# A change to a kernel

A Trainium2 kernel in raw Bass. Each change is traced through the code before it is run; then its result is given, and at the end why.

## The inputs

From the reference program:

~~~python
kernel_name = 'mk_conv_seq_d2_conv_nchw128_r2_345388'
~~~

The reference program's inputs, by name, type and shape:

~~~text
x: float32 [8, 64, 64, 64]
L0_conv_gn_g: float32 [64]
L0_conv_gn_b: float32 [64]
L0_conv_ciw: float32 [64, 64]
L0_conv_cib: float32 [64]
L0_conv_pe: float32 [1000, 64]
L0_conv_ln1g: float32 [64]
L0_conv_ln1b: float32 [64]
L0_conv_wq: float32 [64, 64]
L0_conv_bq: float32 [64]
L0_conv_wk: float32 [64, 64]
L0_conv_bk: float32 [64]
L0_conv_wv: float32 [64, 64]
L0_conv_bv: float32 [64]
L0_conv_win: float32 [192, 64]
L0_conv_bin_: float32 [192]
L0_conv_wout: float32 [64, 64]
L0_conv_bout: float32 [64]
L0_conv_ln2g: float32 [64]
L0_conv_ln2b: float32 [64]
L0_conv_w1: float32 [128, 64]
L0_conv_b1: float32 [128]
L0_conv_w2: float32 [128, 64]
L0_conv_b2: float32 [128]
L0_conv_w3: float32 [64, 128]
L0_conv_b3: float32 [64]
L0_conv_cow: float32 [64, 64]
L0_conv_cob: float32 [64]
L1_conv_w1: float32 [64, 64, 3, 3]
L1_conv_b1: float32 [64]
L1_conv_w2: float32 [64, 64, 3, 3]
L1_conv_b2: float32 [64]
~~~

## The kernel

This version passes the check below. Parts that the changes do not touch are left out, as marked.

~~~python
import concourse.bass as bass
from concourse import mybir
from contextlib import ExitStack
B, C, HW = 8, 64, 64
HEADS = 8
HD = C // HEADS
HID = 2 * C
PIX = HW * HW
TILE = 2 * HW
TILES = PIX // TILE
PAIRS = B // 2
P = 2 * C
SLOTS = HW // 2 + 1
PADW = HW + 2
STEPS = 3
H_STEP = 1.0 / 3.0
TAPS = 3
POOL_I = 3
F32, F32R = mybir.dt.float32, mybir.dt.float32r
ALU, ACT, AX = mybir.AluOpType, mybir.ActivationFunctionType, mybir.AxisListType
K_ID, K_CEN, K_GRP, K_MEAN, K_END = 0, P, 2 * P, 3 * P, 3 * P + 2
def wait(eng, sem, n):
    if isinstance(n, int) and n <= 0:
        return
    eng.wait_ge(sem, n)
def setup_weights(nc, d, s, top):
    with ExitStack() as ctx:
        def sb(name, shape, dt=F32):
            return ctx.enter_context(nc.sbuf_tensor(name, shape, dt))
        def ps(name, shape):
            return ctx.enter_context(nc.psum_tensor(name, shape, F32))
        def sem(name):
            return ctx.enter_context(nc.semaphore(name))
# ... lines 34 to 74 left out
        ident, center = top["consts"][:, K_ID:K_ID + P], top["consts"][:, K_CEN:K_CEN + P]
# ... lines 76 to 99 left out
        at = {}
        block = ctx.enter_context(nc.Block())
        def x_pair(p):
            return d["x"][2 * p:2 * p + 2].rearrange("b c h w -> (b c) (h w)")
# ... lines 104 to 106 left out
            def link(ins, name=None):
                n[0] += 1
                ins.then_inc(dve_done, 1)
                dve.wait_ge(dve_done, n[0])
                if name:
                    at[name] = n[0]
# ... lines 113 to 128 left out
            link(dve.tensor_copy(top["cowT"][:, :], pt[1][:, C:2 * C]))
            for k in range(2):
                link(dve.tensor_copy(cowrep[:, k, :], pt[1][0:C, C:2 * C]), "cowT")
# ... lines 132 to 134 left out
            link(dve.tensor_copy(top["w2T"][:, :], pt[2][:, HID:2 * HID]), "w1raw")
# ... lines 136 to 151 left out
            link(dve.tensor_copy(top["w3T"][:, :], pt[1][:, 0:C]))
            dve.wait_ge(pe_done, 9)
            link(dve.tensor_tensor(top["cols"][:, 4:5], pt[2][:, 0:1], top["cols"][:, 4:5], ALU.add))
            link(dve.tensor_tensor(top["cols"][:, 2:3], pt[2][:, 8:9], top["cols"][:, 2:3], ALU.add))
            link(dve.tensor_scalar(top["cols"][:, 8:9], top["cols"][:, 7:8], H_STEP, None, ALU.mult), "small")
# ... lines 157 to 199 left out
        @block.sync
        def _(sp):
            for k, (dst, src) in enumerate(loads):
                if k % 2 == 0:
                    sp.dma_start(dst, src).then_inc(loaded, 16)
            for p in range(PAIRS):
                if p >= 2:
                    sp.wait_ge(dve_done, at[f"x{p - 2}"])
                sp.dma_start(xst[p % 2][:, :], x_pair(p)).then_inc(xin[p % 2], 16)
            sp.wait_ge(dve_done, at["beta"])
            sp.dma_start(top["wcat"][C:C + 1, :, :], beta[:, :]).then_inc(beta_moved, 16)
            sp.wait_ge(beta_moved, 16)
        @block.scalar
        def _(act):
            for k, (dst, src) in enumerate(loads):
                if k % 2 == 1:
                    act.dma_start(dst, src).then_inc(loaded, 16)
        @block.gpsimd
        def _(pool):
            pool.wait_ge(dve_done, at["gvar"])
            pool.tensor_tensor(ga[:, :], gvar[:, :], gexp[:, :], ALU.pow).then_inc(rs_ready, 1)
        @block.tensor
        def _(pe):
            def need(name):
                pe.wait_ge(dve_done, at[name])
            pe.wait_ge(loaded, all_loaded)
            for t in range(3):
                m = pe.transpose(pt[0][0:C, C * t:C * (t + 1)], win[:, t, :], ident[0:C, 0:C])
            m.then_inc(pe_done, 1)
            pe.transpose(pt[1][:, 0:C], wout2[:, :, :].rearrange("p a b -> p (a b)"), ident[0:C, 0:C])
            pe.transpose(pt[1][0:C, 2 * C:2 * C + B], pen[:, :], ident[0:B, 0:B])
            pe.transpose(pt[1][:, C:2 * C], cow2[:, :, :].rearrange("p a b -> p (a b)"),
                         ident[0:C, 0:C]).then_inc(pe_done, 1)
            pe.transpose(pt[2][:, 0:HID], w1n[:, :, :].rearrange("p a b -> p (a b)"), ident)
            pe.transpose(pt[2][:, HID:2 * HID], w2n[:, :, :].rearrange("p a b -> p (a b)"),
                         ident).then_inc(pe_done, 1)
            need("wiT")
            for t in range(3):
                m = pe.matmul(pt[3][0:C, C * t:C * (t + 1)], wqkv[:, t, :], wiT[:, t, :], start=True, stop=True)
            m.then_inc(pe_done, 1)
            need("rq")
            pe.matmul(pt[4][0:C, 0:3 * C], center[0:C, 0:C], rqg[:, :], start=True, stop=True).then_inc(pe_done, 1)
            pe.matmul(pt[5][:, 0:3 * C], reps[:, 0, :], rq[:, :], start=True, stop=False)
            for t in range(3):
                pe.matmul(pt[5][:, C * t:C * (t + 1)], reps[:, 1 + t, :], wiT[:, t, :], start=False, stop=False)
            pe.matmul(pt[5][:, 0:3 * C], ones1[:, :], binr[:, :], start=False, stop=True).then_inc(pe_done, 1)
            need("basis")
            pe.matmul(pt[0][0:C, 0:4 * C], ciw[:, :], basis[:, :], start=True, stop=True).then_inc(pe_done, 1)
            need("cowT")
            pe.matmul(pt[1][:, 0:C], w3n[:, :], top["cowT"][0:C, :], start=True, stop=True).then_inc(pe_done, 1)
            need("w1raw")
            pe.matmul(pt[2][:, 0:1], cowrep[:, :, :].rearrange("p a b -> p (a b)"), vec[:, B3:B3 + 1],
                      start=True, stop=True)
            pe.matmul(pt[2][:, 8:9], w1raw[0:C, :], vec[:, LN2B:LN2B + 1], start=True, stop=True)\
                .then_inc(pe_done, 1)
            for k in range(2):
                need(f"cw{k}")
                if k:
                    need("cwout0")
                for ky in range(TAPS):
                    for kx in range(TAPS):
                        m = pe.transpose(pt[3 + ky][:, C * kx:C * (kx + 1)],
                                         cw2[:, TAPS * ky + kx, :, :].rearrange("p a b -> p (a b)"), ident[0:C, 0:C])
                m.then_inc(pe_done, 1)
            need("means")
            pe.matmul(pt[6][:, 0:PAIRS], group, means[:, :], start=True, stop=True).then_inc(pe_done, 1)
            need("wvar")
            for k, src in enumerate((means, wvar)):
                for e in range(2):
                    m = pe.matmul(pt[7][0:C, B * k + PAIRS * e:B * k + PAIRS * (e + 1)], group[:, C * e:C * (e + 1)],
                                  src[:, :], start=True, stop=True)
            m.then_inc(pe_done, 1)
            need("gb")
            pe.matmul(pt[0][0:C, 0:B], wall[:, 0:C], gb[:, :], start=True, stop=True).then_inc(pe_done, 1)
            need("cvec")
            pe.matmul(pt[1][0:B, 0:4 * C], cvec[:, :], basis[:, :], start=True, stop=True).then_inc(pe_done, 1)
def attention_block(nc, d, top):
    with ExitStack() as ctx:
        def sb(name, shape, dt=F32):
            return ctx.enter_context(nc.sbuf_tensor(name, shape, dt))
        def ps(name, shape):
            return ctx.enter_context(nc.psum_tensor(name, shape, F32))
        def sem(name):
            return ctx.enter_context(nc.semaphore(name))
        N = PAIRS * TILE
        S = B * B * HEADS
        raw = [sb(f"raw{k}", [P, B, 4 * C]) for k in range(2)]
        qkv = [sb(f"qkv{k}", [P, B, 3 * C]) for k in range(2)]
        xr = [sb(f"xr{k}", [P, B, HW]) for k in range(2)]
        prod1 = sb("prod1", [P, HD, S])
        prod2 = sb("prod2", [P, B, B * C])
# ... lines 291 to 297 left out
        shifted = sb("shifted", [P, S])
        exps = sb("exps", [P, S])
        den = sb("den", [P, C])
        rden = sb("rden", [P, C])
        attn = sb("attn", [P, S])
        z = sb("z", [P, N])
        z1 = sb("z1", [P, N])
        cen2 = sb("cen2", [P, N])
        sq2 = sb("sq2", [P, N])
        tn2 = sb("tn2", [P, N])
        gel = [sb(f"gel{e}", [P, N]) for e in range(2)]
        gated = [sb(f"gated{e}", [P, N]) for e in range(2)]
        q_ps = [ps(f"q_ps{k}", [P, 2, 4 * C]) for k in range(2)]
        b2 = ps("b2", [P, 512])
        b3 = ps("b3", [P, 512])
        b4 = ps("b4", [P, 512])
        b5 = ps("b5", [P, 512])
        b6 = ps("b6", [P, 512])
        b7 = ps("b7", [P, 512])
        xt_in = [sem("xt_in0"), sem("xt_in1")]
        xr_in = [sem("xr_in0"), sem("xr_in1")]
        qkv_mm, scoresT_mm, scores_mm, av_mm = sem("qkv_mm"), sem("scoresT_mm"), sem("scores_mm"), sem("av_mm")
        z1_mm, cen2_mm, g_mm, var2_mm = sem("z1_mm"), sem("cen2_mm"), sem("g_mm"), sem("var2_mm")
        rstd2_mm, a_mm, out_mm = sem("rstd2_mm"), sem("a_mm"), sem("out_mm")
        raw_out, scoresT_out, z_out, z1_out = sem("raw_out"), sem("scoresT_out"), sem("z_out"), sem("z1_out")
        sq2_out, cen2_out, exp_out, gelu_out = sem("sq2_out"), sem("cen2_out"), sem("exp_out"), sem("gelu_out")
        stats_done, tiny_done, smax_done, shift_done = sem("stats_done"), sem("tiny_done"), sem("smax_done"), sem("shift_done")
        den_done, rden_done, qkv_done, p1_dve = sem("den_done"), sem("rden_done"), sem("qkv_done"), sem("p1_dve")
        p2_dve, tn2_done, gated_done, x_done = sem("p2_dve"), sem("tn2_done"), sem("gated_done"), sem("x_done")
        var2_done = sem("var2_done")
        rstd1_done, rstd2_done, attn_done = sem("rstd1_done"), sem("rstd2_done"), sem("attn_done")
        p1_pool, p2_pool = sem("p1_pool"), sem("p2_pool")
        ident, center = top["consts"][:, K_ID:K_ID + P], top["consts"][:, K_CEN:K_CEN + P]
        cmean = top["consts"][:, K_MEAN:K_MEAN + 2]
        cols = top["cols"]
        ND, NP = B - POOL_I, POOL_I
        x_flat = d["x"].rearrange("b c h w -> c b (h w)")
        x_rows = d["x"].rearrange("b c h w -> c b h w")
        xs = top["xs"]
        def p1_product(eng, k, i):
            v = qkv[k]
            q = v[:, i, 0:C].rearrange("p (e h) -> p e h", h=HEADS).unsqueeze(2).broadcast_to([P, HD, B, HEADS])
            kk = v[:, :, C:2 * C].rearrange("p j (e h) -> p e j h", h=HEADS)
            out = prod1[:, :, C * i:C * (i + 1)].rearrange("p e (j h) -> p e j h", h=HEADS)
            return eng.tensor_tensor(out, q, kk, ALU.mult)
        def p2_product(eng, k, j):
            a = attn[:, :].rearrange("p (i j h) -> p j i h", i=B, j=B)[:, j].unsqueeze(3).broadcast_to([P, B, HEADS, HD])
            v = qkv[k][:, j, 2 * C:3 * C].rearrange("p (h e) -> p h e", h=HEADS).unsqueeze(1).broadcast_to([P, B, HEADS, HD])
            out = prod2[:, j, :].rearrange("p (i h e) -> p i h e", i=B, h=HEADS)
            return eng.tensor_tensor(out, a, v, ALU.mult)
        def pe_qkv(pe, t, k, g):
            if g == 0:
                pe.wait_ge(xt_in[k], 16 * ((t - k) // 2 + 1) if isinstance(t, int) else (t - k) * 8 + 16)
            wait(pe, raw_out, 4 * t + g - 1)
            for e in range(2):
                m = pe.matmul(q_ps[g % 2][:, e, :], top["xt"][k][:, 2 * g + e, :], top["wcat"][:, 2 * g + e, :],
                              start=True, stop=True)
            m.then_inc(qkv_mm, 1)
        def pe_scores_t(pe, t):
            wait(pe, p1_dve, ND * (t + 1))
            wait(pe, p1_pool, NP * (t + 1))
            wait(pe, tn2_done, t - 1)
            for blk in range(4):
                for e in range(HD):
                    m = pe.matmul(b2[:, P * blk:P * (blk + 1)], prod1[:, e, P * blk:P * (blk + 1)], ident,
                                  start=(e == 0), stop=(e == HD - 1), is_transpose=True)
            m.then_inc(scoresT_mm, 1)
        def pe_scores(pe, t):
            wait(pe, scoresT_out, t + 1)
            wait(pe, shift_done, t)
            for blk in range(4):
                m = pe.transpose(b3[:, P * blk:P * (blk + 1)], scoresT[:, blk, :], ident)
            m.then_inc(scores_mm, 1)
        def pe_av(pe, t):
            wait(pe, p2_dve, ND * (t + 1))
            wait(pe, p2_pool, NP * (t + 1))
            wait(pe, gated_done, 2 * t - 1)
            for p in range(PAIRS):
                for j in range(B):
                    m = pe.matmul(b4[:, TILE * p:TILE * (p + 1)], prod2[:, j, P * p:P * (p + 1)], ident,
                                  start=(j == 0), stop=(j == B - 1), is_transpose=True)
            m.then_inc(av_mm, 1)
        def pe_z1(pe, t, k):
            wait(pe, z_out, t + 1)
            wait(pe, x_done, 4 * t)
            pe.matmul(b5[:, :], top["woutT"][:, :], z[:, :], start=True, stop=False)
            for p in range(PAIRS):
                m = pe.matmul(b5[:, TILE * p:TILE * (p + 1)], traw[k][:, 2 * p:2 * p + 2, :], ident,
                              start=False, stop=(p == PAIRS - 1), is_transpose=True)
            m.then_inc(z1_mm, 1)
        traw = [sb(f"traw{k}", [P, B, C]) for k in range(2)]
        def pe_center(pe, t):
            wait(pe, z1_out, t + 1)
            pe.matmul(b4[:, :], center, z1[:, :], start=True, stop=True).then_inc(cen2_mm, 1)
        def pe_g(pe, t, e):
            if e == 0:
                wait(pe, gated_done, 2 * t)
            half = slice(C * e, C * e + C)
            pe.matmul((b6, b7)[e][:, :], top["w2T"][half, :], z1[half, :], start=True, stop=True).then_inc(g_mm, 1)
        def pe_var2(pe, t):
            wait(pe, sq2_out, t + 1)
            for p in range(PAIRS):
                m = pe.matmul(b2[:, 2 * p:2 * p + 2], sq2[:, TILE * p:TILE * (p + 1)], cmean, start=True, stop=True)
            m.then_inc(var2_mm, 1)
        def pe_rstd2(pe, t):
            wait(pe, rrep_done, t + 1)
            for p in range(PAIRS):
                m = pe.transpose(b2[:, TILE * p:TILE * (p + 1)],
                                 rrep[:, 2 * p:2 * p + 2, :].rearrange("p a b -> p (a b)"), ident)
            m.then_inc(rstd2_mm, 1)
        rrep = sb("rrep", [P, B, C])
        rrep_done = sem("rrep_done")
        def pe_a(pe, t, e):
            if e == 0:
                wait(pe, tn2_done, t + 1)
            wait(pe, gelu_out, 2 * t + e + 1)
            half = slice(C * e, C * e + C)
            pe.matmul((b4, b6)[e][:, :], top["w1T"][half, :], tn2[half, :], start=True, stop=True).then_inc(a_mm, 1)
        def rows(ap, r):
            return ap.rearrange("p (q r w) -> p r q w", q=PAIRS, r=2)[:, r]
        def pe_cow(pe, t, e):
            half = slice(C * e, C * e + C)
            for r in range(2):
                dst = slice(C * (1 - r), C * (1 - r) + C)
                pe.matmul((b5, b7)[e][dst, 0:PAIRS * HW], top["cowT"][half, :], rows(z1[half, :], r),
                          start=True, stop=False)
        def pe_out(pe, t, e):
            wait(pe, gated_done, 2 * t + e + 1)
            for r in range(2):
                dst = slice(C * (1 - r), C * (1 - r) + C)
                m = pe.matmul((b5, b7)[e][dst, 0:PAIRS * HW], top["w3T"][:, :], rows(gated[e][:, :], r),
                              start=False, stop=True)
            m.then_inc(out_mm, 1)
        def act_raw(act, t, k, g):
            wait(act, qkv_mm, 4 * t + g + 1)
            if g == 0:
                wait(act, z1_mm, t - 1)
                wait(act, qkv_done, B * (t - 1))
            act.activation(traw[k][:, 2 * g:2 * g + 2, :], q_ps[g % 2][:, :, 0:C], ACT.Identity)
            act.activation(raw[k][:, 2 * g:2 * g + 2, C:4 * C], q_ps[g % 2][:, :, C:4 * C], ACT.Identity)\
                .then_inc(raw_out, 1)
        def act_scores_t(act, t):
            wait(act, scoresT_mm, t + 1)
            wait(act, scores_mm, t)
            act.activation(scoresT[:, :, :].rearrange("p a b -> p (a b)"), b2[:, :], ACT.Identity).then_inc(scoresT_out, 1)
        def act_z(act, t):
            wait(act, av_mm, t + 1)
            wait(act, z1_mm, t)
            act.activation(z[:, :], b4[:, :], ACT.Identity).then_inc(z_out, 1)
        def act_z1(act, t):
            wait(act, z1_mm, t + 1)
            act.activation(z1[:, :], b5[:, :], ACT.Identity, bias=cols[:, 1:2]).then_inc(z1_out, 1)
        def act_center(act, t):
            wait(act, cen2_mm, t + 1)
            wait(act, var2_mm, t)
            wait(act, tn2_done, t)
            act.activation(sq2[:, :], b4[:, :], ACT.Square).then_inc(sq2_out, 1)
            act.activation(cen2[:, :], b4[:, :], ACT.Identity).then_inc(cen2_out, 1)
        def act_exp(act, t):
            wait(act, shift_done, t + 1)
            wait(act, attn_done, t)
            wait(act, den_done, t)
            act.activation(exps[:, :], shifted[:, :], ACT.Exp, scale=float(HD) ** -0.5).then_inc(exp_out, 1)
        def act_gelu(act, t, e):
            wait(act, g_mm, 2 * t + e + 1)
            wait(act, gated_done, 2 * t + e - 1)
            act.activation(gel[e][:, :], (b6, b7)[e][:, :], ACT.Gelu, bias=cols[:, 3:4]).then_inc(gelu_out, 1)
        def dve_softmax_max(dve, t):
            wait(dve, scores_mm, t + 1)
            wait(dve, shift_done, t)
            view = b3[:, :].rearrange("p (i j h) -> p i h j", i=B, j=B)
            dve.tensor_reduce(smax[:, :].rearrange("p (i h) -> p i h", i=B), view, AX.X, ALU.max).then_inc(smax_done, 1)
            wait(dve, smax_done, t + 1)
            wait(dve, exp_out, t)
            top_of = smax[:, :].rearrange("p (i h) -> p i h", i=B).unsqueeze(2).broadcast_to([P, B, B, HEADS])
            dve.tensor_tensor(shifted[:, :].rearrange("p (i j h) -> p i j h", i=B, j=B),
                              b3[:, :].rearrange("p (i j h) -> p i j h", i=B, j=B), top_of, ALU.subtract)\
                .then_inc(shift_done, 1)
        def dve_softmax_sum(dve, t):
            wait(dve, exp_out, t + 1)
            wait(dve, rden_done, t)
            dve.tensor_reduce(den[:, :].rearrange("p (i h) -> p i h", i=B),
                              exps[:, :].rearrange("p (i j h) -> p i h j", i=B, j=B), AX.X, ALU.add).then_inc(den_done, 1)
            wait(dve, den_done, t + 1)
            wait(dve, attn_done, t)
            dve.reciprocal(rden[:, :], den[:, :]).then_inc(rden_done, 1)
        def dve_stats(dve, t, k, g):
            wait(dve, raw_out, 4 * t + g + 1)
            if g == 0:
                wait(dve, tiny_done, 5 * t)
            for i in (2 * g, 2 * g + 1):
                dve.bn_stats(st1[:, i, :], traw[k][:, i, :]).then_inc(stats_done, 1)
        def dve_var1(dve, t):
            wait(dve, stats_done, B * (t + 1))
            wait(dve, rstd1_done, t)
            dve.tensor_tensor(tiny[:, 0, :], st1[:, :, 1], st1[:, :, 4], ALU.subtract).then_inc(tiny_done, 1)
            dve.tensor_tensor(tiny[:, 1, :], st1[:, :, 2], st1[:, :, 5], ALU.add).then_inc(tiny_done, 1)
            wait(dve, tiny_done, 5 * t + 2)
            dve.scalar_tensor_tensor(tiny[:, 2, :], tiny[:, 0, :], C / 4.0, tiny[:, 0, :], ALU.mult, ALU.mult)\
                .then_inc(tiny_done, 1)
            wait(dve, tiny_done, 5 * t + 3)
            dve.tensor_tensor(tiny[:, 2, :], tiny[:, 2, :], tiny[:, 1, :], ALU.add).then_inc(tiny_done, 1)
            wait(dve, tiny_done, 5 * t + 4)
            dve.tensor_scalar(tiny[:, 3, :], tiny[:, 2, :], 1.0 / C, 1e-5, ALU.mult, ALU.add).then_inc(tiny_done, 1)
        def dve_qkv(dve, t, k):
            wait(dve, rstd1_done, t + 1)
            wait(dve, p2_pool, NP * (t - 1))
            wait(dve, p2_dve, ND * (t - 1))
            for i in range(B):
                dve.scalar_tensor_tensor(qkv[k][:, i, :], raw[k][:, i, C:4 * C], rstd1[:, i:i + 1], top["brep"][:, :],
                                         ALU.mult, ALU.add).then_inc(qkv_done, 1)
        def dve_p1(dve, t, k):
            wait(dve, qkv_done, B * (t + 1))
            wait(dve, scoresT_mm, t)
            for i in range(ND):
                p1_product(dve, k, i).then_inc(p1_dve, 1)
        def dve_rrep(dve, t):
            wait(dve, rstd2_done, t + 1)
            wait(dve, rstd2_mm, t)
            dve.tensor_scalar(rrep[:, :, :], rstd2[:, :].unsqueeze(2).broadcast_to([P, B, C]), 1.0, None, ALU.mult)\
                .then_inc(rrep_done, 1)
        def dve_p2(dve, t, k, js):
            wait(dve, attn_done, t + 1)
            wait(dve, av_mm, t)
            for j in js:
                p2_product(dve, k, j).then_inc(p2_dve, 1)
        def dve_var2(dve, t):
            wait(dve, var2_mm, t + 1)
            wait(dve, rstd2_done, t)
            dve.tensor_scalar(var2[:, :], b2[:, 0:B], 1e-5, None, ALU.add).then_inc(var2_done, 1)
        def dve_tn2(dve, t):
            wait(dve, rstd2_mm, t + 1)
            wait(dve, cen2_out, t + 1)
            wait(dve, a_mm, 2 * t)
            dve.tensor_tensor(tn2[:, :], b2[:, :], cen2[:, :], ALU.mult).then_inc(tn2_done, 1)
        def dve_gated(dve, t, e):
            wait(dve, a_mm, 2 * t + e + 1)
            wait(dve, gelu_out, 2 * t + e + 1)
            wait(dve, out_mm, 2 * t + e - 1)
            dve.scalar_tensor_tensor(gated[e][:, :], (b4, b6)[e][:, :], cols[:, 2:3], gel[e][:, :], ALU.add, ALU.mult)\
                .then_inc(gated_done, 1)
        def dve_x(dve, t, k):
            if isinstance(t, int):
                dve.wait_ge(xr_in[k], 32 * ((t - k) // 2 + 1))
            else:
                dve.wait_ge(xr_in[k], (t - k) * 16 + 32)
            for e in range(2):
                wait(dve, out_mm, 2 * t + e + 1)
                for r in range(2):
                    half = slice(C * (1 - r), C * (1 - r) + C)
                    dve.scalar_tensor_tensor(
                        xs[half, e::2, bass.ds(t + r, 1), :].rearrange("p q s w -> p q (s w)"),
                        (b5, b7)[e][half, 0:PAIRS * HW].rearrange("p (q w) -> p q w", q=PAIRS),
                        cols[half, 4:5], xr[k][half, e::2, :], ALU.add, ALU.add).then_inc(x_done, 1)
        def pool_rstd1(pool, t):
            wait(pool, tiny_done, 5 * t + 5)
            wait(pool, qkv_done, B * t)
            pool.tensor_tensor(rstd1[:, :], tiny[:, 3, :], top["half"][:, :], ALU.pow).then_inc(rstd1_done, 1)
        def pool_attn(pool, t):
            wait(pool, rden_done, t + 1)
            wait(pool, p2_dve, ND * t)
            wait(pool, p2_pool, NP * t)
            r = rden[:, :].rearrange("p (i h) -> p i h", i=B).unsqueeze(2).broadcast_to([P, B, B, HEADS])
            pool.tensor_tensor(attn[:, :].rearrange("p (i j h) -> p i j h", i=B, j=B),
                               exps[:, :].rearrange("p (i j h) -> p i j h", i=B, j=B), r, ALU.mult).then_inc(attn_done, 1)
        def pool_p2(pool, t, k, js):
            wait(pool, attn_done, t + 1)
            wait(pool, av_mm, t)
            for j in js:
                p2_product(pool, k, j).then_inc(p2_pool, 1)
        def pool_rstd2(pool, t):
            wait(pool, var2_done, t + 1)
            wait(pool, rrep_done, t)
            pool.tensor_tensor(rstd2[:, :], var2[:, :], top["half"][:, :], ALU.pow).then_inc(rstd2_done, 1)
        def pool_p1(pool, t, k):
            wait(pool, qkv_done, B * (t + 1))
            wait(pool, scoresT_mm, t)
            for i in range(ND, B):
                p1_product(pool, k, i).then_inc(p1_pool, 1)
        def sp_xt(sp, t, k):
            wait(sp, qkv_mm, 4 * (t - 1))
            src = x_flat[:, :, bass.ds(t * TILE, TILE)]
            sp.dma_start(top["xt"][k][0:C, :, :], src).then_inc(xt_in[k], 16)
        def sp_xr(sp, t, k):
            wait(sp, x_done, 4 * (t - 1))
            for r in range(2):
                half = slice(C * (1 - r), C * (1 - r) + C)
                sp.dma_start(xr[k][half, :, :],
                             x_rows[:, :, bass.ds(2 * t + r, 1), :].rearrange("c b r w -> c b (r w)")).then_inc(xr_in[k], 16)
        def pe_iteration(pe, t, k, fin, mid, new):
            if fin:
                pe_av(pe, t)
            if mid:
                pe_scores_t(pe, t + 1)
            if fin:
                pe_z1(pe, t, k)
            if mid:
                pe_scores(pe, t + 1)
            if new:
                for g in range(3):
                    pe_qkv(pe, t + 2, k, g)
            if fin:
                pe_center(pe, t)
            if new:
                pe_qkv(pe, t + 2, k, 3)
            if fin:
                pe_g(pe, t, 0)
                pe_var2(pe, t)
                pe_g(pe, t, 1)
                pe_cow(pe, t, 0)
                pe_rstd2(pe, t)
                pe_a(pe, t, 0)
                pe_a(pe, t, 1)
                pe_cow(pe, t, 1)
                pe_out(pe, t, 0)
                pe_out(pe, t, 1)
        def act_iteration(act, t, k, fin, mid, new):
            if fin:
                act_z(act, t)
            if mid:
                act_scores_t(act, t + 1)
            if fin:
                act_z1(act, t)
            if new:
                act_raw(act, t + 2, k, 0)
                act_raw(act, t + 2, k, 1)
            if mid:
                act_exp(act, t + 1)
            if fin:
                act_center(act, t)
            if new:
                act_raw(act, t + 2, k, 2)
                act_raw(act, t + 2, k, 3)
            if fin:
                act_gelu(act, t, 0)
                act_gelu(act, t, 1)
        def dve_iteration(dve, t, k, fin, mid, new):
            if mid:
                dve_softmax_max(dve, t + 1)
            if new:
                dve_stats(dve, t + 2, k, 0)
                dve_stats(dve, t + 2, k, 1)
            if mid:
                dve_softmax_sum(dve, t + 1)
            if new:
                dve_stats(dve, t + 2, k, 2)
                dve_stats(dve, t + 2, k, 3)
                dve_var1(dve, t + 2)
            if fin:
                dve_var2(dve, t)
            if mid:
                dve_p2(dve, t + 1, 1 - k, range(0, 2))
            if fin:
                dve_rrep(dve, t)
            if mid:
                dve_p2(dve, t + 1, 1 - k, range(2, ND))
            if fin:
                dve_tn2(dve, t)
            if new:
                dve_qkv(dve, t + 2, k)
            if fin:
                dve_gated(dve, t, 0)
                dve_gated(dve, t, 1)
            if new:
                dve_p1(dve, t + 2, k)
            if fin:
                dve_x(dve, t, k)
        def pool_iteration(pool, t, k, fin, mid, new):
            if mid:
                pool_attn(pool, t + 1)
            if new:
                pool_rstd1(pool, t + 2)
            if fin:
                pool_rstd2(pool, t)
            if mid:
                pool_p2(pool, t + 1, 1 - k, range(ND, B))
            if new:
                pool_p1(pool, t + 2, k)
        def sp_iteration(sp, t, k, fin, mid, new):
            if new:
                if not isinstance(t, int) or t + 4 < TILES:
                    sp_xt(sp, t + 4, k)
                sp_xr(sp, t + 2, k)
        def run(eng, iteration):
            for t in range(-2, 2):
                iteration(eng, t, t % 2, t >= 0, t >= -1, True)
            with eng.Fori(1, TILES // 2 - 2) as pair:
                for k in range(2):
                    iteration(eng, pair * 2 + k, k, True, True, True)
            for t in range(TILES - 4, TILES):
                iteration(eng, t, t % 2, True, t + 1 < TILES, t + 2 < TILES)
        block = ctx.enter_context(nc.Block())
        @block.tensor
        def _(pe):
            run(pe, pe_iteration)
        @block.scalar
        def _(act):
            run(act, act_iteration)
        @block.vector
        def _(dve):
            run(dve, dve_iteration)
        @block.gpsimd
        def _(pool):
            run(pool, pool_iteration)
        @block.sync
        def _(sp):
            sp_xt(sp, 0, 0)
            sp_xt(sp, 1, 1)
            run(sp, sp_iteration)
def conv_steps(nc, d, top):
    with ExitStack() as ctx:
        def sb(name, shape, dt=F32):
            return ctx.enter_context(nc.sbuf_tensor(name, shape, dt))
        def sem(name):
            return ctx.enter_context(nc.semaphore(name))
        xs, cols = top["xs"], top["cols"]
        a_hi, a_lo = (sb(n, [P, SLOTS, PADW], F32R) for n in ("a_hi", "a_lo"))
        m_hi, m_lo = (sb(n, [P, SLOTS + 1, PADW], F32R) for n in ("m_hi", "m_lo"))
        RING = 3
        evac = [sb(f"evac{k}", [P, 8, HW]) for k in range(RING)]
        result = sb("result", [P, SLOTS, HW])
        banks = [ctx.enter_context(nc.psum_tensor(f"conv{k}", [P, 8, HW], F32)) for k in range(8)]
        zeroed, conv_mm, evac_out, split_x, split_m = sem("zeroed"), sem("conv_mm"), sem("evac_out"), sem("split_x"), sem("split_m")
        x_added, hi_done, result_done, stored = sem("x_added"), sem("hi_done"), sem("result_done"), sem("stored")
        QA = [(8 * q, 8) for q in range(4)] + [(SLOTS - 1, 1)]
        QM = [(8 * q, 8) for q in range(4)]
        PER_STEP = len(QA) + len(QM)
        PER_IMAGE = STEPS * PER_STEP
        tiles = [(s, c, q) for s in range(STEPS) for c in range(2) for q in range(len((QM, QA)[c]))]
        NA, NM = len(QA), len(QM)
        def bank_free(n):
            before = [k for k in range(n) if k % 8 == n % 8]
            return before[-1] + 1 if before else [k for k in range(PER_IMAGE) if k % 8 == n % 8][-1] + 1 - PER_IMAGE
        def pe_image(pe, img, first):
            for n, (s, c, q) in enumerate(tiles):
                base = img * PER_IMAGE
                need = bank_free(n)
                if not (first and need <= 0):
                    pe.wait_ge(evac_out, base + need)
                if c == 0:
# ... lines 738 to 751 left out
                m.then_inc(conv_mm, 1)
        def act_image(act, img, first):
            for n, (s, c, q) in enumerate(tiles):
                act.wait_ge(conv_mm, img * PER_IMAGE + n + 1)
                s0, cnt = (QM, QA)[c][q]
                if not (first and n < RING):
                    act.wait_ge(*freed(img, n))
                if c == 0:
                    act.activation(evac[n % RING][:, 0:cnt, :], banks[n % 8][:, 0:cnt, :], ACT.Relu,
                                   bias=cols[:, 6:7]).then_inc(evac_out, 1)
                else:
                    act.activation(evac[n % RING][:, 0:cnt, :], banks[n % 8][:, 0:cnt, :], ACT.Identity,
                                   bias=cols[:, 8:9], scale=H_STEP).then_inc(evac_out, 1)
        def freed(img, n):
            k = n - RING
            back = 0 if k >= 0 else 1
            s, c, q = tiles[k % PER_IMAGE]
            if c == 0:
                return split_m, (img * (NM * STEPS)) + (NM * s + q + 1 - back * NM * STEPS)
            return x_added, (img * (XA * STEPS)) + (XA * s + adds(q + 1) - back * XA * STEPS)
        XA = NA + 1
        def adds(q):
            return q + 1 if q else 0
        def split(dve, src, hi, lo, img, count, what):
            dve.tensor_scalar(hi, src, 1.0, None, ALU.mult).then_inc(hi_done, 1)
            dve.wait_ge(hi_done, count)
            dve.tensor_tensor(lo, src, hi.bitcast(F32), ALU.subtract).then_inc(what, 1)
        HI = (NA + NM) * STEPS
        def x_of(img, s0, cnt):
            return xs[:, bass.ds(img, 1), s0:s0 + cnt, :].rearrange("p b s w -> p (b s) w")
        def first_split(dve, img, n0):
            for q, (s0, cnt) in enumerate(QA):
                split(dve, x_of(img, s0, cnt), a_hi[:, s0:s0 + cnt, 1:1 + HW], a_lo[:, s0:s0 + cnt, 1:1 + HW],
                      img, img * HI + (n0 + q + 1), split_x)
        def dve_image(dve, img, last):
            h = NA
            x_adds = 0
            for n, (s, c, q) in enumerate(tiles):
# ... lines 790 to 804 left out
                for part, p0, pc in parts:
                    x_adds += 1
                    xv = xs[part, bass.ds(img, 1), p0:p0 + pc, :].rearrange("p b s w -> p (b s) w")
                    dve.tensor_tensor(xv, xv, evac[n % RING][part, p0 - s0:p0 - s0 + pc, :], ALU.add).then_inc(x_added, 1)
                dve.wait_ge(x_added, img * (XA * STEPS) + x_adds)
                if s < STEPS - 1:
# ... lines 811 to 819 left out
        STORED = 16 * 2 * NM
        def sp_image(sp, img):
            for q in range(NM):
                sp.wait_ge(result_done, img * NA + q + 2)
                s0 = 8 * q
                sp.dma_start(out[bass.ds(img, 1), 0, :, s0:s0 + 8, :].rearrange("b c p w -> (b c) p w"),
                             result[C:P, s0:s0 + 8, :]).then_inc(stored, 16)
                sp.dma_start(out[bass.ds(img, 1), 1, :, s0:s0 + 8, :].rearrange("b c p w -> (b c) p w"),
                             result[0:C, s0 + 1:s0 + 9, :]).then_inc(stored, 16)
        block = ctx.enter_context(nc.Block())
        @block.tensor
        def _(pe):
            pe.wait_ge(zeroed, 6)
            pe_image(pe, 0, True)
            with pe.Fori(1, B) as img:
                pe_image(pe, img, False)
        @block.scalar
        def _(act):
            act_image(act, 0, True)
            with act.Fori(1, B) as img:
                act_image(act, img, False)
        @block.vector
        def _(dve):
            for t in (a_hi, a_lo, m_hi, m_lo):
                dve.memset(t[:, :, :].bitcast(F32), 0.0).then_inc(zeroed, 1)
            dve.memset(xs[0:C, :, 0, :], 0.0).then_inc(zeroed, 1)
            dve.memset(xs[C:P, :, SLOTS - 1, :], 0.0).then_inc(zeroed, 1)
            dve.wait_ge(zeroed, 6)
            first_split(dve, 0, 0)
            dve_image(dve, 0, False)
            with dve.Fori(1, B - 1) as img:
                dve_image(dve, img, False)
            dve_image(dve, B - 1, True)
        @block.sync
        def _(sp):
            with sp.Fori(0, B) as img:
                sp_image(sp, img)
            sp.wait_ge(stored, STORED * B)
def program(nc, d):
    with ExitStack() as ctx:
        def sb(name, shape, dt=F32):
            return ctx.enter_context(nc.sbuf_tensor(name, shape, dt))
        top = {
            "consts": sb("consts", [P, K_END]),
            "cols": sb("cols", [P, 9]),
            "half": sb("half", [P, B]),
            "xt": [sb(f"xt{k}", [C + 1, B, TILE]) for k in range(2)],
            "wcat": sb("wcat", [C + 1, B, 4 * C]),
# ... lines 868 to 872 left out
            "xs": sb("xs", [P, B, SLOTS, HW]),
# ... lines 874 to 877 left out
_INS = ["x"] + ["L0_conv_" + n for n in (
    "gn_g gn_b ciw cib pe ln1g ln1b wq bq wk bk wv bv win bin_ wout bout ln2g ln2b w1 b1 w2 b2 w3 b3 cow cob").split()] \
    + ["L1_conv_" + n for n in "w1 b1 w2 b2".split()]
def kernel(**inputs):
# ... lines 882 to 888 left out
        half = slice(C * k, C * k + C)
# ... lines 890 to 895 left out
    for name in _INS:
        a = np.ascontiguousarray(inputs[name])
        arrays[f"in_{name}"] = a
        d[name] = nc.dram_tensor(f"in_{name}", a.shape, mb.dt.from_np(a.dtype), kind="ExternalInput").ap()
    arrays["in_consts"] = consts
    d["consts"] = nc.dram_tensor("in_consts", consts.shape, mb.dt.float32, kind="ExternalInput").ap()
    d["out"] = nc.dram_tensor("out_y", (B, C, HW, HW), mb.dt.float32, kind="ExternalOutput").ap()
# ... lines 903 to 906 left out
~~~

## The check

Each version is built for the chip and then run in the instruction-level simulator with its race detector on. The run must end, and the outputs must be finite and agree with the reference within bounds. A version can fail by a data race, a semaphore race, a deadlock, NaN or inf, wrong values, a read of memory that it has not written, or a refusal by the build. The simulator fills memory that was never written with NaN and refuses most reads of bytes that still belong to an earlier tile.

## Change 1, to the kernel above

~~~diff
--- before.py
+++ after.py
@@ -301,7 +301,7 @@
         rden = sb("rden", [P, C])
         attn = sb("attn", [P, S])
         z = sb("z", [P, N])
-        z1 = sb("z1", [P, N])
+        z1 = [sb(f"z1_{k}", [P, N]) for k in range(2)]
         cen2 = sb("cen2", [P, N])
         sq2 = sb("sq2", [P, N])
         tn2 = sb("tn2", [P, N])
@@ -379,28 +379,32 @@
             m.then_inc(av_mm, 1)
         def pe_z1(pe, t, k):
             wait(pe, z_out, t + 1)
-            wait(pe, x_done, 4 * t)
+            wait(pe, x_done, 2 * (t - 1))
             pe.matmul(b5[:, :], top["woutT"][:, :], z[:, :], start=True, stop=False)
             for p in range(PAIRS):
                 m = pe.matmul(b5[:, TILE * p:TILE * (p + 1)], traw[k][:, 2 * p:2 * p + 2, :], ident,
                               start=False, stop=(p == PAIRS - 1), is_transpose=True)
             m.then_inc(z1_mm, 1)
         traw = [sb(f"traw{k}", [P, B, C]) for k in range(2)]
-        def pe_center(pe, t):
+        def pe_center(pe, t, k):
             wait(pe, z1_out, t + 1)
-            pe.matmul(b4[:, :], center, z1[:, :], start=True, stop=True).then_inc(cen2_mm, 1)
-        def pe_g(pe, t, e):
+            pe.matmul(b4[:, :], center, z1[k][:, :], start=True, stop=True).then_inc(cen2_mm, 1)
+        def pe_g(pe, t, k, e):
             if e == 0:
                 wait(pe, gated_done, 2 * t)
+            else:
+                wait(pe, gelu_out, 2 * t)
             half = slice(C * e, C * e + C)
-            pe.matmul((b6, b7)[e][:, :], top["w2T"][half, :], z1[half, :], start=True, stop=True).then_inc(g_mm, 1)
+            pe.matmul((b6, b7)[e][:, :], top["w2T"][half, :], z1[k][half, :], start=True, stop=True).then_inc(g_mm, 1)
         def pe_var2(pe, t):
             wait(pe, sq2_out, t + 1)
+            wait(pe, tn2_done, t)
             for p in range(PAIRS):
                 m = pe.matmul(b2[:, 2 * p:2 * p + 2], sq2[:, TILE * p:TILE * (p + 1)], cmean, start=True, stop=True)
             m.then_inc(var2_mm, 1)
         def pe_rstd2(pe, t):
             wait(pe, rrep_done, t + 1)
+            wait(pe, var2_done, t + 1)
             for p in range(PAIRS):
                 m = pe.transpose(b2[:, TILE * p:TILE * (p + 1)],
                                  rrep[:, 2 * p:2 * p + 2, :].rearrange("p a b -> p (a b)"), ident)
@@ -410,23 +414,23 @@
         def pe_a(pe, t, e):
             if e == 0:
                 wait(pe, tn2_done, t + 1)
-            wait(pe, gelu_out, 2 * t + e + 1)
+                wait(pe, cen2_out, t + 2)
+            else:
+                wait(pe, gelu_out, 2 * t + 1)
             half = slice(C * e, C * e + C)
             pe.matmul((b4, b6)[e][:, :], top["w1T"][half, :], tn2[half, :], start=True, stop=True).then_inc(a_mm, 1)
         def rows(ap, r):
             return ap.rearrange("p (q r w) -> p r q w", q=PAIRS, r=2)[:, r]
-        def pe_cow(pe, t, e):
+        def out_of(e, r):
+            return b5[C * (1 - r):C * (1 - r) + C, PAIRS * HW * e:PAIRS * HW * (e + 1)]
+        def pe_cow(pe, t, k, e):
             half = slice(C * e, C * e + C)
             for r in range(2):
-                dst = slice(C * (1 - r), C * (1 - r) + C)
-                pe.matmul((b5, b7)[e][dst, 0:PAIRS * HW], top["cowT"][half, :], rows(z1[half, :], r),
-                          start=True, stop=False)
+                pe.matmul(out_of(e, r), top["cowT"][half, :], rows(z1[k][half, :], r), start=True, stop=False)
         def pe_out(pe, t, e):
             wait(pe, gated_done, 2 * t + e + 1)
             for r in range(2):
-                dst = slice(C * (1 - r), C * (1 - r) + C)
-                m = pe.matmul((b5, b7)[e][dst, 0:PAIRS * HW], top["w3T"][:, :], rows(gated[e][:, :], r),
-                              start=False, stop=True)
+                m = pe.matmul(out_of(e, r), top["w3T"][:, :], rows(gated[e][:, :], r), start=False, stop=True)
             m.then_inc(out_mm, 1)
         def act_raw(act, t, k, g):
             wait(act, qkv_mm, 4 * t + g + 1)
@@ -444,9 +448,9 @@
             wait(act, av_mm, t + 1)
             wait(act, z1_mm, t)
             act.activation(z[:, :], b4[:, :], ACT.Identity).then_inc(z_out, 1)
-        def act_z1(act, t):
+        def act_z1(act, t, k):
             wait(act, z1_mm, t + 1)
-            act.activation(z1[:, :], b5[:, :], ACT.Identity, bias=cols[:, 1:2]).then_inc(z1_out, 1)
+            act.activation(z1[k][:, :], b5[:, :], ACT.Identity, bias=cols[:, 1:2]).then_inc(z1_out, 1)
         def act_center(act, t):
             wait(act, cen2_mm, t + 1)
             wait(act, var2_mm, t)
@@ -506,10 +510,10 @@
             for i in range(B):
                 dve.scalar_tensor_tensor(qkv[k][:, i, :], raw[k][:, i, C:4 * C], rstd1[:, i:i + 1], top["brep"][:, :],
                                          ALU.mult, ALU.add).then_inc(qkv_done, 1)
-        def dve_p1(dve, t, k):
+        def dve_p1(dve, t, k, images):
             wait(dve, qkv_done, B * (t + 1))
             wait(dve, scoresT_mm, t)
-            for i in range(ND):
+            for i in images:
                 p1_product(dve, k, i).then_inc(p1_dve, 1)
         def dve_rrep(dve, t):
             wait(dve, rstd2_done, t + 1)
@@ -541,14 +545,15 @@
                 dve.wait_ge(xr_in[k], 32 * ((t - k) // 2 + 1))
             else:
                 dve.wait_ge(xr_in[k], (t - k) * 16 + 32)
-            for e in range(2):
-                wait(dve, out_mm, 2 * t + e + 1)
-                for r in range(2):
-                    half = slice(C * (1 - r), C * (1 - r) + C)
-                    dve.scalar_tensor_tensor(
-                        xs[half, e::2, bass.ds(t + r, 1), :].rearrange("p q s w -> p q (s w)"),
-                        (b5, b7)[e][half, 0:PAIRS * HW].rearrange("p (q w) -> p q w", q=PAIRS),
-                        cols[half, 4:5], xr[k][half, e::2, :], ALU.add, ALU.add).then_inc(x_done, 1)
+            wait(dve, out_mm, 2 * t + 2)
+            for r in range(2):
+                half = slice(C * (1 - r), C * (1 - r) + C)
+                place = xs[half, :, bass.ds(t + r, 1), :].rearrange("p b s w -> p b (s w)")
+                dve.scalar_tensor_tensor(
+                    place.rearrange("p (q e) w -> p e q w", e=2),
+                    b5[half, :].rearrange("p (e q w) -> p e q w", e=2, q=PAIRS),
+                    cols[half, 4:5], xr[k][half, :, :].rearrange("p (q e) w -> p e q w", e=2),
+                    ALU.add, ALU.add).then_inc(x_done, 1)
         def pool_rstd1(pool, t):
             wait(pool, tiny_done, 5 * t + 5)
             wait(pool, qkv_done, B * t)
@@ -579,59 +584,71 @@
             src = x_flat[:, :, bass.ds(t * TILE, TILE)]
             sp.dma_start(top["xt"][k][0:C, :, :], src).then_inc(xt_in[k], 16)
         def sp_xr(sp, t, k):
-            wait(sp, x_done, 4 * (t - 1))
+            wait(sp, x_done, 2 * (t - 1))
             for r in range(2):
                 half = slice(C * (1 - r), C * (1 - r) + C)
                 sp.dma_start(xr[k][half, :, :],
                              x_rows[:, :, bass.ds(2 * t + r, 1), :].rearrange("c b r w -> c b (r w)")).then_inc(xr_in[k], 16)
-        def pe_iteration(pe, t, k, fin, mid, new):
-            if fin:
+        def pe_iteration(pe, t, k, new, mid, cur, old):
+            if cur:
                 pe_av(pe, t)
+            if old:
+                pe_rstd2(pe, t - 1)
+            if cur:
+                pe_z1(pe, t, k)
             if mid:
                 pe_scores_t(pe, t + 1)
-            if fin:
-                pe_z1(pe, t, k)
+            if new:
+                pe_qkv(pe, t + 2, k, 0)
             if mid:
                 pe_scores(pe, t + 1)
             if new:
-                for g in range(3):
-                    pe_qkv(pe, t + 2, k, g)
-            if fin:
-                pe_center(pe, t)
+                pe_qkv(pe, t + 2, k, 1)
+                pe_qkv(pe, t + 2, k, 2)
+            if cur:
+                pe_center(pe, t, k)
             if new:
                 pe_qkv(pe, t + 2, k, 3)
-            if fin:
-                pe_g(pe, t, 0)
+            if old:
+                pe_a(pe, t - 1, 0)
+                pe_a(pe, t - 1, 1)
+                pe_cow(pe, t - 1, 1 - k, 0)
+                pe_out(pe, t - 1, 0)
+                pe_cow(pe, t - 1, 1 - k, 1)
+                pe_out(pe, t - 1, 1)
+            if cur:
+                pe_g(pe, t, k, 0)
                 pe_var2(pe, t)
-                pe_g(pe, t, 1)
-                pe_cow(pe, t, 0)
-                pe_rstd2(pe, t)
-                pe_a(pe, t, 0)
-                pe_a(pe, t, 1)
-                pe_cow(pe, t, 1)
-                pe_out(pe, t, 0)
-                pe_out(pe, t, 1)
-        def act_iteration(act, t, k, fin, mid, new):
-            if fin:
+                pe_g(pe, t, k, 1)
+        def act_iteration(act, t, k, new, mid, cur, old):
+            if cur:
                 act_z(act, t)
+                act_z1(act, t, k)
             if mid:
                 act_scores_t(act, t + 1)
-            if fin:
-                act_z1(act, t)
             if new:
                 act_raw(act, t + 2, k, 0)
+            if mid:
+                act_exp(act, t + 1)
+            if new:
                 act_raw(act, t + 2, k, 1)
-            if mid:
-                act_exp(act, t + 1)
-            if fin:
+                act_raw(act, t + 2, k, 2)
+            if cur:
                 act_center(act, t)
             if new:
-                act_raw(act, t + 2, k, 2)
                 act_raw(act, t + 2, k, 3)
-            if fin:
+            if cur:
                 act_gelu(act, t, 0)
                 act_gelu(act, t, 1)
-        def dve_iteration(dve, t, k, fin, mid, new):
+        def dve_iteration(dve, t, k, new, mid, cur, old):
+            if mid:
+                dve_p1(dve, t + 1, 1 - k, range(0, 2))
+            if old:
+                dve_rrep(dve, t - 1)
+            if mid:
+                dve_p1(dve, t + 1, 1 - k, range(2, ND))
+            if old:
+                dve_tn2(dve, t - 1)
             if mid:
                 dve_softmax_max(dve, t + 1)
             if new:
@@ -643,49 +660,49 @@
                 dve_stats(dve, t + 2, k, 2)
                 dve_stats(dve, t + 2, k, 3)
                 dve_var1(dve, t + 2)
-            if fin:
-                dve_var2(dve, t)
             if mid:
                 dve_p2(dve, t + 1, 1 - k, range(0, 2))
-            if fin:
-                dve_rrep(dve, t)
-            if mid:
-                dve_p2(dve, t + 1, 1 - k, range(2, ND))
-            if fin:
-                dve_tn2(dve, t)
+            if old:
+                dve_gated(dve, t - 1, 0)
+            if mid:
+                dve_p2(dve, t + 1, 1 - k, range(2, 4))
+            if old:
+                dve_gated(dve, t - 1, 1)
+            if mid:
+                dve_p2(dve, t + 1, 1 - k, range(4, ND))
             if new:
                 dve_qkv(dve, t + 2, k)
-            if fin:
-                dve_gated(dve, t, 0)
-                dve_gated(dve, t, 1)
-            if new:
-                dve_p1(dve, t + 2, k)
-            if fin:
-                dve_x(dve, t, k)
-        def pool_iteration(pool, t, k, fin, mid, new):
-            if mid:
+            if old:
+                dve_x(dve, t - 1, 1 - k)
+            if cur:
+                dve_var2(dve, t)
+        def pool_iteration(pool, t, k, new, mid, cur, old):
+            if old:
+                pool_rstd2(pool, t - 1)
+            if mid:
+                pool_p1(pool, t + 1, 1 - k)
                 pool_attn(pool, t + 1)
             if new:
                 pool_rstd1(pool, t + 2)
-            if fin:
-                pool_rstd2(pool, t)
             if mid:
                 pool_p2(pool, t + 1, 1 - k, range(ND, B))
-            if new:
-                pool_p1(pool, t + 2, k)
-        def sp_iteration(sp, t, k, fin, mid, new):
-            if new:
-                if not isinstance(t, int) or t + 4 < TILES:
-                    sp_xt(sp, t + 4, k)
-                sp_xr(sp, t + 2, k)
+        def sp_iteration(sp, t, k, new, mid, cur, old):
+            if not isinstance(t, int) or t + 4 < TILES:
+                sp_xt(sp, t + 4, k)
+            if mid:
+                sp_xr(sp, t + 1, 1 - k)
         def run(eng, iteration):
-            for t in range(-2, 2):
-                iteration(eng, t, t % 2, t >= 0, t >= -1, True)
-            with eng.Fori(1, TILES // 2 - 2) as pair:
+            def peeled(t):
+                exists = [0 <= u < TILES for u in (t + 2, t + 1, t, t - 1)]
+                iteration(eng, t, t % 2, *exists)
+            first, last = 4, TILES - 4
+            for t in range(-2, first):
+                peeled(t)
+            with eng.Fori(first // 2, last // 2) as pair:
                 for k in range(2):
-                    iteration(eng, pair * 2 + k, k, True, True, True)
-            for t in range(TILES - 4, TILES):
-                iteration(eng, t, t % 2, True, t + 1 < TILES, t + 2 < TILES)
+                    iteration(eng, pair * 2 + k, k, True, True, True, True)
+            for t in range(last, TILES + 1):
+                peeled(t)
         block = ctx.enter_context(nc.Block())
         @block.tensor
         def _(pe):
~~~

### Trace

1. Hunks, in order.
   - `z1` becomes two SBUF tensors `z1[k]`.
   - `pe_z1` waits `x_done` 2*(t-1) instead of 4*t.
   - `pe_center`, `pe_g`, `pe_cow` and `act_z1` take `k`. `pe_g` gains a `gelu_out` wait for e=1 (b7).
   - `pe_var2` gains a `tn2_done` wait and `pe_rstd2` a `var2_done` wait (b2).
   - `pe_a` waits `cen2_out` t+2 for e=0 (b4) and `gelu_out` 2t+1 for e=1 (b6).
   - `out_of` puts both output halves in b5.
   - `dve_p1` takes a range.
   - `dve_x` makes two increments of `x_done` per tile instead of four. `sp_xr` follows that count.
   - All five `*_iteration` functions are rescheduled and take an `old` argument for tile t-1; PE, DVE and Pool have a stage for it. `run` peels -2..3, loops pairs 2..13, then peels 28..32.
   - `pe_av`, `pe_scores_t`, `act_z`, `act_center` and `dve_gated` are not edited.

2. `z1` and space. One extra [128, 512] fp32 tensor adds 2 KiB per partition, a small growth. `act_z1(t, k)` writes `z1[k]`. `pe_center` and `pe_g` read it in iteration t, and `pe_cow(t-1, 1-k)` reads the other copy in iteration t. The next writer of that copy is `act_z1(t+1)`, behind `z1_mm` t+2. That matmul follows `pe_cow(t-1)` on the PE, whose matmuls complete in program order by the Trainium skill's TensorE page. The reuse is ordered.

3. b5. Does the shared bank lose partial sums? In iteration t the PE issues z1(t), then center(t), which waits `z1_out` t+1, so ACT has read b5. Then come cow(t-1,0), out(t-1,0), cow(t-1,1), out(t-1,1). The Trainium skill's PSUM page says a starting matmul clears the written bits of the whole bank for its quadrants, but not the data. Half 0 is finished by `pe_out(…, 0)` before half 1 starts, and the second group uses columns 256..511. `dve_x` waits `out_mm` 2t+2, so it reads after both. The next `pe_z1(t)` waits `x_done` 2(t-1). Two increments per tile make that the end of dve_x(t-2), which is the tile last put in b5. This closes.

4. b2. The order is rstd2(t-1), scores_t(t+1), var2(t). `pe_scores_t(t+1)` waits `tn2_done` t, which is dve_tn2(t-1). That needs `rstd2_mm` t, issued earlier in the same PE iteration, and `cen2_out` t from the previous iteration. DVE reaches tn2(t-1) after rrep(t-1) and p1(t+1), before softmax. No cycle is seen there. The var2 matmul in b2 then waits `sq2_out` t+1 and `tn2_done` t. act_center(t) comes after act_scores_t(t+1) on ACT, so the scores are out of b2 before that write.

5. b4. Its users are av(t), act_z(t), center(t), act_center(t), a(t-1,0) and gated(t-1,0). The unedited `pe_av` holds `wait(pe, gated_done, 2 * t - 1)`. `dve_gated` increments once per e, so the count 2t-1 is reached only after gated(0,·) to gated(t-2,·), which give 2t-2, and then gated(t-1,0). In the old schedule pe_a(t-1,0) ran in iteration t-1, ahead of av(t). In the new one `pe_a(pe, t - 1, 0)` stands in iteration t, after `pe_av(pe, t)`. Can the wait be met?

6. First trips on the PE.
   - t=-2: only qkv(0).
   - t=-1: scores_t(0), qkv(1,0), scores(0), qkv(1,1..3). `mid` is true because tile 0 exists.
   - t=0: `cur` is true and `old` is false (u=-1). av(0) has the threshold -1, which the helper `wait` skips. Then z1(0), scores_t(1), qkv(2,0), scores(1), qkv(2,1), qkv(2,2), center(0), qkv(2,3), g(0,0), var2(0), g(0,1). No pe_a is issued.
   - t=1: the first instruction is av(1). Its waits are `p2_dve` 10, `p2_pool` 6 and `gated_done` 1.

7. Who can raise `gated_done` to 1? Only `dve_gated(0, 0)`, which DVE issues in iteration 1 under `if old`. It begins with `wait(dve, a_mm, 2 * t + e + 1)`, that is `a_mm` >= 1. `a_mm` is incremented only in `pe_a`. The first such call is pe_a(0,0) in PE iteration 1, behind av(1), pe_rstd2(0), z1(1), scores_t(2) and center(1). The semaphore wait sits on the PE's own in-order stream, so pe_a(0,0) is never reached. PE waits for DVE and DVE for PE. DVE in fact stops even earlier: `dve_rrep(0)` passes, but `dve_tn2(0)` waits `rstd2_mm` 1, which pe_rstd2(0) behind av(1) would supply.

8. Could execution stop or fail before av(1)?
   - Iteration -1: pool runs p1(0), then attn(0), which needs `rden_done` 1. DVE runs p1(0) and softmax(0) from scores(0); ACT runs scores_t(0), raw(1,0), exp(0). The p2 products for tile 0 follow.
   - Iteration 0: av(0) finds `p2_dve` 5 and `p2_pool` 3. z, z1 and scores_t(1) proceed, since DVE p1(1) and pool p1(1) need only `qkv_done` 16. center(0) gets `z1_out` 1, and gelu(0,·) follows g(0,·).
   - On these trips `z1[0]`, `cen2`, `sq2` and `gel` have first writes only, and the b2 and b5 handovers are ordered as in steps 3 and 4. No earlier fault shows.

9. Remaining places. `sp_xr(t+1)` waits `x_done` 2t, the end of dve_x(t-1), the last reader of that `xr` copy. `dve_x` thresholds on `xr_in` still match 32 per tile per copy. The new 4-D views in `dve_x` keep partitions in dim 0 with one PSUM input, `b5`. `pe_a(t-1,0)` waits `cen2_out` t+1, which act_center(t) supplies earlier than gelu(t), so that wait adds no cycle. The lines left out of the image functions and `program` do not bear on this phase.

10. Weighing. The only fault found is the stale threshold in `pe_av`: `gated_done` 2t-1 with pe_a(t-1,0) now issued after av(t). It is certain on every schedule, at t=1, in the peeled trips. The forecast is that the attention block stops with PE held at av(1) and DVE at tn2(0), the others waiting on them.

Verdict before the run: it deadlocks (chance of passing: 2 in 100).

### Result

The version was refused by the build.

~~~text
AssertionError: scalar_tensor_tensor: in1 lowers to [[512, 64], [64, 2], [128, 4], [1, 64]], which has 3 free dimensions of more than one element; the compiler back end takes at most two besides the partition dimension (contiguous dimensions merge: slice or rearrange the operand so that they do, or issue one scalar_tensor_tensor per outer index) (the compiler back end: "ScalarTensorTensor instruction requires 2D or 3D inputs")
  line 700, in run: peeled(t)
  line 697, in peeled: iteration(eng, t, t % 2, *exists)
  line 676, in dve_iteration: dve_x(dve, t - 1, 1 - k)
  line 552, in dve_x: dve.scalar_tensor_tensor(
~~~

## Trying a fix

The message refuses `in1` of the `scalar_tensor_tensor` in `dve_x`: `xr` viewed as `p e q w`, steps 64, 128 and 1, counts 2, 4 and 64. `e` steps inside `q`, so nothing merges and three free dimensions remain; two are allowed. The change's merging of both halves into one instruction caused it. One instruction per `e` leaves `q` and `w`; `x_done` then counts four per tile, so both waits need `4 * (t - 1)`. Two deadlocks also wait behind the build: `pe_av`, as steps 5 to 7 found, needs only `gated(t-2,0)`, count 2t-3; and `pe_a(31,0)` in iteration 32 asks `cen2_out` for 33, while 32 tiles give 32. The count must stop at `TILES`.

~~~diff
--- before.py
+++ after.py
@@ -372,5 +372,5 @@
             wait(pe, p2_dve, ND * (t + 1))
             wait(pe, p2_pool, NP * (t + 1))
-            wait(pe, gated_done, 2 * t - 1)
+            wait(pe, gated_done, 2 * t - 3)
             for p in range(PAIRS):
                 for j in range(B):
@@ -380,5 +380,5 @@
         def pe_z1(pe, t, k):
             wait(pe, z_out, t + 1)
-            wait(pe, x_done, 2 * (t - 1))
+            wait(pe, x_done, 4 * (t - 1))
             pe.matmul(b5[:, :], top["woutT"][:, :], z[:, :], start=True, stop=False)
             for p in range(PAIRS):
@@ -415,5 +415,5 @@
             if e == 0:
                 wait(pe, tn2_done, t + 1)
-                wait(pe, cen2_out, t + 2)
+                wait(pe, cen2_out, min(t + 2, TILES) if isinstance(t, int) else t + 2)
             else:
                 wait(pe, gelu_out, 2 * t + 1)
@@ -549,10 +549,9 @@
             for r in range(2):
                 half = slice(C * (1 - r), C * (1 - r) + C)
-                place = xs[half, :, bass.ds(t + r, 1), :].rearrange("p b s w -> p b (s w)")
-                dve.scalar_tensor_tensor(
-                    place.rearrange("p (q e) w -> p e q w", e=2),
-                    b5[half, :].rearrange("p (e q w) -> p e q w", e=2, q=PAIRS),
-                    cols[half, 4:5], xr[k][half, :, :].rearrange("p (q e) w -> p e q w", e=2),
-                    ALU.add, ALU.add).then_inc(x_done, 1)
+                for e in range(2):
+                    dve.scalar_tensor_tensor(
+                        xs[half, e::2, bass.ds(t + r, 1), :].rearrange("p q s w -> p q (s w)"),
+                        out_of(e, r).rearrange("p (q w) -> p q w", q=PAIRS),
+                        cols[half, 4:5], xr[k][half, e::2, :], ALU.add, ALU.add).then_inc(x_done, 1)
         def pool_rstd1(pool, t):
             wait(pool, tiny_done, 5 * t + 5)
@@ -585,5 +584,5 @@
             sp.dma_start(top["xt"][k][0:C, :, :], src).then_inc(xt_in[k], 16)
         def sp_xr(sp, t, k):
-            wait(sp, x_done, 2 * (t - 1))
+            wait(sp, x_done, 4 * (t - 1))
             for r in range(2):
                 half = slice(C * (1 - r), C * (1 - r) + C)
~~~

The `dve_x` operands return to the shapes that built before, with both halves still in `b5`. In `b4`, `pe_out(t-2,1)` already waits past count 2t-3, and `cen2_out` covers the reads before `pe_a`. In iteration 32, `rrep_done` 32 places `dve_x(30)` before `pe_cow(31)` reuses `b5`. The main risk is an unguarded handover in the first or last peeled trips, or another build limit; the recount of each engine's order finds none, so a pass is likely. Chance of passing: 83 in 100.

The patched version failed with a data race.

~~~text
PsumBankConflict: PSUM bank conflict (core 0): PE WRITE(b5) and the earlier PE WRITE(b5) both use PSUM bank 5, partitions 64-95, and nothing orders them: the earlier instruction is PE instruction #275 and engine PE is only synchronized with PE instructions through #273. PSUM collision: two Tensor Engine matmuls from different row tiles (stationary operands at SBUF partitions 0 and 64, tiling mode 64x64) write the same PSUM bank quadrant (partitions 64-127 and 64-127) without ordering. The PE array runs different row tiles of one tiling mode concurrently; on trn2 this is NRT error 1004 (PSUM_COLLISION) at 4 or more fp32 columns per matmul and silently wrong sums at 1-2 columns. Order the two with a semaphore wait, or put them on different banks. (neuron-cc's scheduler fences such pairs, in a pass concourse does not run; Tile serializes the accesses to each PSUM bank.)
[cut]
~~~

### A second try, on top of the first

The first try's operands now build; the run gets past its point and shows a fault that the refusal hid. Two PE writes in `b5` at partitions 64-127 come from row tiles 0 and 64, both in mode 64x64. They are the `r=0` matmuls of `pe_cow(…, 0)` and `pe_cow(…, 1)`, with `cowT` starting at 0 and 64. By count, #273 is likely `pe_a(…, 0)`, which the `gated_done` wait covers, and #275 the first half's `cow` matmul. The change set this off with `out_of`, which puts both halves in one bank instead of `b5` and `b7`. Before its second half, the PE must wait for completion of the first: `out_mm` 2t+1, raised by `pe_out(…, 0)`, covers every earlier matmul there and keeps `b7` free.

~~~diff
--- before.py
+++ after.py
@@ -425,4 +425,6 @@
             return b5[C * (1 - r):C * (1 - r) + C, PAIRS * HW * e:PAIRS * HW * (e + 1)]
         def pe_cow(pe, t, k, e):
+            if e:
+                wait(pe, out_mm, 2 * t + 1)
             half = slice(C * e, C * e + C)
             for r in range(2):
~~~

`pe_out(…, 0)` is issued before the new wait and its own wait is already met, so the count arrives without a cycle. Between one tile's second half and the next tile's first, `pe_z1` waits on `x_done`; in iteration 32, `rrep_done` does that work. In `b6`, `gelu_out` and `gated_done` separate the row tiles. The remaining risk is another unordered bank use later in the loop, none of which shows in the recount. Chance of passing: 86 in 100.

The patched version passed the check.

The run confirms that the operands build and that the whole version, with both halves in `b5`, passes; it was not run on a chip. The last patch cures the row-tile fault. It holds the second `pe_cow` half until `pe_out(…, 0)` has completed, and the first patch gives up the fused add. The waits in `pe_av` and `pe_a` were not tested alone. "keeps `b7` free" is false: `pe_g` writes `b7`. "must wait" ignores separate banks.

## Why change 1 failed

For the refusal, the rule that decides is the message's limit on free dimensions; before the change, the loop over `e` kept every operand within it. The output `place` also had three free dimensions that do not merge, with steps 2112, 4224 and 1, but the message names only `in1`.

The run of the first patch showed a second fault. The Trainium skill's PSUM page says that different row tiles may not write one bank at the same time and that software has to order them. `pe_cow` takes its two halves of `cowT` from different row tiles. Before the change they wrote different banks, `b5` and `b7`, so no wait between them was needed. Program order on the PE is not that wait. Completion of `pe_out(…, 0)`, waited for on `out_mm`, supplies the order.

On a chip. The build refuses this version, so no program exists and nothing reaches a chip.

The trace in hindsight. Step 9 passed over the refusal: "The new 4-D views in `dve_x` keep partitions in dim 0 with one PSUM input". The sentence is true but does not clear the views, since it leaves the number of free dimensions unasked.

Step 3's "This closes" is too early. It checks the written bits, the columns and the reader of `b5`, but not that the two `cow` halves start from different row tiles. Its "Half 0 is finished by `pe_out(…, 0)` before half 1 starts" rests on the order of issue: no wait in the code held the second half for completion of the first.

Step 8's "need only `qkv_done` 16" left out `scoresT_mm` 1, for which both p1(1) calls also wait. `pe_scores_t(0)` gives it in iteration -1, so nothing turns on it.

The deadlock of steps 5 to 7 follows from the printed waits, but was not run, because the build stops first. In the patched version `pe_av` waits `2 * t - 3`, so av(1) skips the wait.

Step 9 also tested `cen2_out` only on a middle trip, and its "which act_center(t) supplies" is false at t=32, where no act_center(32) is issued. Tile 31 would ask for 33 of 32 increments: a second hang, not run, which the `min` in the patched version removes. Step 10's "The only fault found" left out three faults. Its forecast of a stop at av(1), and the verdict of a deadlock, are false as predictions of this result, since nothing ran.

To carry over. When a change fuses several `scalar_tensor_tensor` calls into one with a permuting rearrange, write each operand's step and count list, merge what is contiguous, and check that at most two free dimensions remain. Do this before following semaphores, since a build refusal precedes any hang. When matmul outputs move into one PSUM bank, compare the start partitions of their stationary operands too: different row tiles of one tiling mode that write the same quadrant of the bank need a wait for completion or an explicit drain between them.
